# A change to a kernel

A Trainium2 kernel in raw Bass. Each change is traced through the code before it is run; then its result is given, and at the end why.

## The inputs

From the reference program:

~~~python
kernel_name = 'mk_conv_preact_d4_conv_nhwc768_17d6ec'
~~~

The reference program's inputs, by name, type and shape:

~~~text
x: float32 [2, 32, 32, 768]
L0_conv_w_qkv: float32 [1280, 768]
L0_conv_w_out: float32 [768, 768]
L1_conv_qkv_w: float32 [2304, 768]
L1_conv_qkv_b: float32 [2304]
L1_conv_proj_w: float32 [768, 768]
L1_conv_proj_b: float32 [768]
L1_conv_rel_pos_h: float32 [127, 64]
L1_conv_rel_pos_w: float32 [127, 64]
L2_conv_qkv_w: float32 [2304, 768]
L2_conv_qkv_b: float32 [2304]
L2_conv_proj_w: float32 [768, 768]
L2_conv_proj_b: float32 [768]
L3_conv_w_qkv: float32 [768, 2304]
L3_conv_b_qkv: float32 [2304]
L3_conv_w_proj: float32 [768, 768]
L3_conv_b_proj: float32 [768]
L3_conv_rel_pos_h: float32 [63, 64]
L3_conv_rel_pos_w: float32 [63, 64]
~~~

## The kernel

This version passes the check below. Parts that the changes do not touch are left out, as marked.

~~~python
from contextlib import ExitStack
import concourse.bass as bass
from concourse import mybir
F32 = mybir.dt.float32
F32R = mybir.dt.float32r
ALU = mybir.AluOpType
ACT = mybir.ActivationFunctionType
AX = mybir.AxisListType
P = 128
SIDE = 32
TOK = SIDE * SIDE
IMAGES = 2
C = 768
CH = C // P
D = 64
PAIRS = C // (2 * D)
KV_PAIRS0 = 2
GROUPS = 32
PER_GROUP = C // GROUPS
HALF = 512
QT = TOK // P
REL = 2 * SIDE - 1
RPL = 4
KSIZE = 7
# ... lines 25 to 27 left out
def near(t):
    return max(t - 1, 0), min(t + 1, QT - 1) + 1
def steps(kind):
    if kind == 0:
        return [(kt, near(kt)[0] * P, near(kt)[1] * P) for kt in range(QT)]
    return [(kt, q, q + HALF) for kt in range(QT) for q in (0, HALF)]
def value_parts(kind, n):
    kt, lo, hi = steps(kind)[n]
    cuts = [(a, b) for a, b in ((lo, min(hi, HALF)), (max(lo, HALF), hi)) if a < b]
    before = steps(kind)[:n]
    return [(a, b, not any(s[1] < (a // HALF + 1) * HALF and s[2] > a // HALF * HALF for s in before))
            for a, b in cuts]
KV = (KV_PAIRS0, PAIRS)
STEPS = (len(steps(0)), len(steps(1)))
# ... lines 42 to 48 stand in the diff
    "q_ps": (12, 12), "q_act0": (6, 6), "q_act1": (6, 6), "q_dve0": (6, 6), "q_dve1": (6, 6), "bk_ready": (1, 1),
    "relh_ps": (0, 16), "relw_ps": (0, 16), "relh_done": (0, 16), "relw_done": (0, 16),
    "k_ps": (2 * KV[0], 2 * KV[1]), "k_act": (2 * KV[0], 2 * KV[1]), "k_dve": (2 * KV[0], 2 * KV[1]),
    "v_ps": (2 * KV[0], 2 * KV[1]), "v_done": (2 * KV[0], 2 * KV[1]),
# ... lines 53 to 66 stand in the diff
    def at(self, name, local):
        first = START.get(name, 0) + (IMAGES * RAISED[name][0] if self.kind else 0)
        return self.n * RAISED[name][self.kind] + (local + first)
def build(nc, xT_in, wq_in, wk_in, wv_in, wo_in, params_in, bv_in, rel_in, onehot_in, mask_in,
          ident_in, ind_in, indT_in, out):
    with ExitStack() as ctx:
        def sb(name, shape, dt=F32):
            return ctx.enter_context(nc.sbuf_tensor(name, shape, dt))
        def ps(name):
# ... lines 76 to 88 stand in the diff
        wv = sb("wv", [P, CH, P])
        par = sb("par", [P, 3, CH])
# ... lines 91 to 97 stand in the diff
        bst = sb("bst", [P, CH, 2, 6])
        mv = sb("mv", [P, CH, 2])
        gsum = sb("gsum", [GROUPS, 2])
        cmean = sb("cmean", [P, CH])
        dev = sb("dev", [P, CH])
        var = sb("var", [P, CH])
        root = sb("root", [P, CH])
        rstd = sb("rstd", [P, CH])
        newt = sb("newt", [P, CH])
        nshift = sb("nshift", [P, CH])
        maxb, scb, pvb, pjb = ps("maxb"), ps("scb"), ps("pvb"), ps("pjb")
        S = {name: ctx.enter_context(nc.semaphore(name)) for name in RAISED}
        const_in = ctx.enter_context(nc.semaphore("const_in"))
        const_done = ctx.enter_context(nc.semaphore("const_done"))
        x_in = ctx.enter_context(nc.semaphore("x_in"))
        out_done = ctx.enter_context(nc.semaphore("out_done"))
        passed = ctx.enter_context(nc.semaphore("passed"))
        block = ctx.enter_context(nc.Block())
# ... lines 116 to 121 stand in the diff
            with eng.Fori(0, LAYERS - 1) as layer:
                with eng.Fori(0, IMAGES) as b:
                    body(Unit(1, layer * IMAGES + b, b, layer + 1))
        def pairs_of(eng, kind, kv_body, pair_body):
            if kind == 0:
                with eng.Fori(0, KV_PAIRS0) as g:
                    kv_body(g)
                    with eng.Fori(0, PAIRS // KV_PAIRS0) as i:
                        pair_body(g * (PAIRS // KV_PAIRS0) + i, i * KV_PAIRS0 + g)
            else:
                with eng.Fori(0, PAIRS) as p:
                    kv_body(p)
                    pair_body(p, p)
        @block.sync
        def _(sp):
            for dst, src in ((ident[:], ident_in), (ind[:], ind_in), (indT[:], indT_in),
                             (kop[D:P, 0, :], onehot_in), (kop[D:P, 1, :], onehot_in)):
                sp.dma_start(dst, src).then_inc(const_in, 16)
            for b in range(IMAGES):
                for c in range(CH):
                    sp.dma_start(xT[:, c, b * TOK:(b + 1) * TOK],
                                 xT_in[c * P:(c + 1) * P, b * TOK:(b + 1) * TOK]).then_inc(x_in, 16)
            def unit(u):
                for h in range(2):
                    sp.wait_ge(S[f"added{h}"], u.at(f"added{h}", 0))
# ... lines 147 to 154 stand in the diff
                        sp.dma_start(wq[:, slot], src[u.layer, slot]).then_inc(S[f"wq_in{slot}"], 16)
                    with sp.Fori(1, PAIRS // 2) as i:
                        for slot in range(2):
                            sp.wait_ge(S[used], u.at(used, i * 4 + (2 * slot - 2)))
                            sp.dma_start(wq[:, slot], src[u.layer, i * 2 + slot]).then_inc(S[f"wq_in{slot}"], 16)
                in_twos(wq_in, "q_ps", "proj_ps", 0)
                if u.kind:
                    for n in range(SIDE // RPL):
                        if n < 2:
                            sp.wait_ge(S["q_ps"], u.at("q_ps", 12))
                        else:
                            sp.wait_ge(S["relw_ps"], u.at("relw_ps", 2 * n - 2))
                        sp.dma_start(rel_tables(n % 2), rel_in[u.layer - 1, n]).then_inc(S[f"wq_in{n % 2}"], 16)
                with sp.Fori(0, KV[u.kind]) as n:
                    sp.wait_ge(S["k_ps"], u.at("k_ps", n * 2))
                    sp.dma_start(wk[:], wk_in[u.layer, n]).then_inc(S["wk_in"], 16)
                    sp.wait_ge(S["v_ps"], u.at("v_ps", n * 2))
                    sp.dma_start(wv[:], wv_in[u.layer, n]).then_inc(S["wv_in"], 16)
                in_twos(wo_in, "proj_ps", *(("relw_ps", SIDE // 2) if u.kind else ("q_ps", 12)))
            units(sp, unit)
            for h in range(2):
                sp.wait_ge(S[f"added{h}"], START[f"added{h}"] + 6 * LAYERS * IMAGES)
            for c in range(CH):
                sp.dma_start(out[c * P:(c + 1) * P, :], xT[:, c, :]).then_inc(out_done, 16)
            sp.wait_ge(out_done, 16 * CH)
        @block.tensor
        def _(pe):
            for name in LIFTED["pe"]:
                pe.sem_inc(S[name], 1)
            pe.wait_ge(const_in, 16 * 5)
            pe.wait_ge(const_done, 3)
            def groups(u, base, rhs, step):
                pe.wait_ge(S["gn_dve"], u.at("gn_dve", step))
                for c in range(CH):
                    mm = pe.matmul(pjb[0:GROUPS, 0, 0:1], ind[:, c, :], rhs(c), start=(c == 0), stop=(c == CH - 1))
                mm.then_inc(S["gn_pe"], 1)
                pe.wait_ge(S["gn_dve"], u.at("gn_dve", step + 1))
                for c in range(CH):
                    mm = pe.matmul(pjb[:, 1, c:c + 1], indT[:, c * P:(c + 1) * P], gsum[:, base:base + 1],
                                   start=True, stop=True)
                mm.then_inc(S["gn_pe"], 1)
            def project(u, first, rhs, done, freed):
                with pe.Fori(0, PAIRS // 2) as i:
                    for slot in range(2):
                        pe.wait_ge(S[f"wq_in{slot}"], u.at(f"wq_in{slot}", i * 16 + (first + 1) * 16))
                        for h in range(2):
                            freed(h, i * 2 + slot)
                            for c in range(CH):
                                mm = pe.matmul(pjb[:, h, :], wq[:, slot, c, :], rhs(c, h),
                                               start=(c == 0), stop=(c == CH - 1))
                            mm.then_inc(S[done], 1)
            def unit(u):
# ... lines 207 to 209 left out
                pe.sem_inc(passed, 1)
                def q_freed(h, n):
                    pe.wait_ge(S[f"q_act{h}"], u.at(f"q_act{h}", n))
                    pe.wait_ge(S[f"q_dve{h}"], u.at(f"q_dve{h}", n))
# ... lines 214 to 216 left out
                pe.sem_inc(passed, 1)
                if u.kind:
                    rows = qo[:].rearrange("p n (h w) -> p n h w", w=SIDE)
                    for g in range(SIDE // 2):
# ... lines 221 to 225 left out
                        for i in range(2):
                            r = 2 * g + i
                            mm = pe.matmul(scb[0:D, g % 2, i * 192:(i + 1) * 192],
                                           rel_tables(slot)[:, 0, r % RPL, :], rows[:, :, r, :],
                                           start=True, stop=True)
                        mm.then_inc(S["relh_ps"], 1)
                        if g >= 2:
                            pe.wait_ge(S["relw_done"], u.at("relw_done", g - 1))
                        for i in range(2):
                            r = 2 * g + i
                            mm = pe.matmul(maxb[D:P, g % 2, i * 192:(i + 1) * 192],
                                           rel_tables(slot)[:, 1, r % RPL, :], rows[:, :, :, r],
                                           start=True, stop=True)
                        mm.then_inc(S["relw_ps"], 1)
# ... lines 240 to 247 stand in the diff
                                           start=(c == 0), stop=(c == CH - 1))
                        mm.then_inc(S["k_ps"], 1)
                def v_tile(n, t):
                    if t == 0:
                        pe.wait_ge(S["wv_in"], u.at("wv_in", n * 16 + 16))
                    for c in range(CH):
                        mm = pe.matmul(scb[:, t // 4, t % 4 * P:(t % 4 + 1) * P], xn[:, c, t * P:(t + 1) * P],
                                       wv[:, c, :], start=(c == 0), stop=(c == CH - 1))
                    if t % 4 == 3:
                        mm.then_inc(S["v_ps"], 1)
                def max_tile(head, e, t):
                    if t == 0:
                        pe.wait_ge(S["qr_ready"], u.at("qr_ready", head + 1))
                    if u.kind == 0:
                        if t >= 2:
                            pe.wait_ge(S["max_done"], u.at("max_done", head * QT + (t - 1)))
                        lo, hi = near(t)
                        mm = pe.matmul(maxb[:, t % 2, 0:(hi - lo) * P], qr[:, t * P:(t + 1) * P],
                                       kr[:, e, lo * P:hi * P], start=True, stop=True)
                    else:
                        if t >= 1:
                            pe.wait_ge(S["max_done"], u.at("max_done", head * QT + t))
                        for h in range(2):
                            mm = pe.matmul(maxb[:, h, :], qr[:, t * P:(t + 1) * P],
                                           kr[:, e, h * HALF:(h + 1) * HALF], start=True, stop=True)
                    mm.then_inc(S["max_ps"], 1)
                def shift(head):
                    for h in range(2):
# ... lines 276 to 308 stand in the diff
                        pe.wait_ge(S["k_act"], u.at("k_act", n * 2 + h + 1))
                        pe.wait_ge(S["k_dve"], u.at("k_dve", n * 2 + h + 1))
                    if u.kind == 0:
                        pe.wait_ge(S["v_done"], u.at("v_done", n * 2 + 2))
                    pe.sem_inc(passed, 1)
                def pair(n, p):
                    for t in range(QT):
                        max_tile(n * 2, 0, t)
                        if u.kind and t + 2 < QT:
                            v_tile(n, t + 2)
                    shift(n * 2)
                    if u.kind:
                        pe.wait_ge(S["v_done"], u.at("v_done", n * 2 + 2))
# ... lines 322 to 334 stand in the diff
                    pe.wait_ge(S[f"added{h}"], u.at(f"added{h}", n))
                project(u, RAISED["wq_in0"][u.kind] // 16 - 3, lambda c, h: qo[:, c, h * HALF:(h + 1) * HALF], "proj_ps", p_freed)
            units(pe, unit)
        @block.scalar
        def _(act):
            for name in LIFTED["act"]:
                act.sem_inc(S[name], 1)
            def unit(u):
                act.wait_ge(S["gn_dve"], u.at("gn_dve", 9))
                act.activation(root[:], var[:], ACT.Sqrt).then_inc(S["gn_act"], 1)
                act.wait_ge(S["params_in"], u.at("params_in", RAISED["params_in"][u.kind]))
                with act.Fori(0, PAIRS) as p:
                    for h in range(2):
# ... lines 348 to 366 stand in the diff
                    for h in range(2):
                        act.wait_ge(S["k_ps"], u.at("k_ps", n * 2 + h + 1))
                        act.sem_inc(passed, 1)
                        src, cols = pjb[0:D, h, :], slice(h * HALF, (h + 1) * HALF)
                        act.activation(kr[0:D, 0, cols], src, ACT.Identity, bias=bk8[0:D, bass.ds(n, 1)], scale=0.125)
# ... lines 372 to 400 stand in the diff
                b0 = u.image * TOK
                def did(ins, step):
                    ins.then_inc(S["gn_dve"], 1)
                    dve.wait_ge(S["gn_dve"], u.at("gn_dve", step))
                    dve.sem_inc(passed, 1)
                for h in range(2):
                    dve.wait_ge(S[f"added{h}"], u.at(f"added{h}", 0))
                for c in range(CH):
                    for h in range(2):
                        a = dve.bn_stats(bst[:, c, h, :], xT[:, c, bass.ds(b0 + h * HALF, HALF)])
# ... lines 411 to 415 left out
                did(dve.tensor_scalar(gsum[:, 0:1], pjb[0:GROUPS, 0, 0:1], 1.0 / PER_GROUP, None, ALU.mult), 3)
                dve.wait_ge(S["gn_pe"], u.at("gn_pe", 2))
                did(dve.tensor_copy(cmean[:], pjb[:, 1, 0:CH]), 4)
                did(dve.tensor_tensor(dev[:], mv[:, :, 0], cmean[:], ALU.subtract), 5)
                did(dve.tensor_tensor(dev[:], dev[:], dev[:], ALU.mult), 6)
                did(dve.tensor_tensor(dev[:], dev[:], mv[:, :, 1], ALU.add), 7)
                dve.wait_ge(S["gn_pe"], u.at("gn_pe", 3))
                did(dve.tensor_scalar(gsum[:, 1:2], pjb[0:GROUPS, 0, 0:1], 1.0 / PER_GROUP, None, ALU.mult), 8)
                dve.wait_ge(S["gn_pe"], u.at("gn_pe", 4))
                did(dve.tensor_scalar(var[:], pjb[:, 1, 0:CH], GN_EPS, None, ALU.add), 9)
                dve.wait_ge(S["gn_act"], u.at("gn_act", 1))
                did(dve.reciprocal(rstd[:], root[:]), 10)
                did(dve.tensor_tensor(newt[:], rstd[:], rstd[:], ALU.mult), 11)
                did(dve.tensor_tensor(newt[:], newt[:], var[:], ALU.mult), 12)
                did(dve.tensor_scalar(newt[:], newt[:], -0.5, 1.5, ALU.mult, ALU.add), 13)
                did(dve.tensor_tensor(rstd[:], rstd[:], newt[:], ALU.mult), 14)
                did(dve.scalar_tensor_tensor(nshift[:], cmean[:], -1.0, rstd[:], ALU.mult, ALU.mult), 15)
                for c in range(CH):
                    a = dve.tensor_scalar(xn[:, c, :], xT[:, c, bass.ds(b0, TOK)], rstd[:, c:c + 1],
                                          nshift[:, c:c + 1], ALU.mult, ALU.add)
                a.then_inc(S["xn_ready"], 1)
                dve.wait_ge(S["params_in"], u.at("params_in", RAISED["params_in"][u.kind]))
                dve.tensor_scalar(bk8[:], par[:, 1, :], 0.125, None, ALU.mult).then_inc(S["bk_ready"], 1)
                with dve.Fori(0, PAIRS) as p:
# ... lines 440 to 457 stand in the diff
                    dve.wait_ge(S["bk_ready"], u.at("bk_ready", 1))
                    for h in range(2):
                        dve.wait_ge(S["k_ps"], u.at("k_ps", n * 2 + h + 1))
                        src, cols = pjb[D:P, h, :], slice(h * HALF, (h + 1) * HALF)
                        dve.tensor_scalar(kr[0:D, 1, cols], src, 0.125, bk8[D:P, bass.ds(n, 1)], ALU.mult, ALU.add)
# ... lines 463 to 473 stand in the diff
                            dve.wait_ge(S[f"q_act{h}"], u.at(f"q_act{h}", PAIRS))
                            dve.wait_ge(S[f"q_dve{h}"], u.at(f"q_dve{h}", PAIRS))
                        if u.kind:
# ... lines 477 to 485 stand in the diff
                        src = maxb[:, t % 2, 0:(near(t)[1] - near(t)[0]) * P]
                    else:
                        src = maxb[:].rearrange("p a b -> p (a b)")
                    dve.tensor_reduce(negmax[:, e, t:t + 1], src, AX.X, ALU.max, negate=True) \
# ... lines 490 to 513 stand in the diff
                        if u.kind and t == 3:
                            v_read(n, 0)
                    if u.kind:
# ... lines 517 to 535 stand in the diff
                        cols = bass.ds(b0 + h * HALF, HALF)
                        dve.scalar_tensor_tensor(xT[:, c, cols], pjb[:, h, :], par[:, 2, bass.ds(c, 1)],
                                                 xT[:, c, cols], ALU.add, ALU.add).then_inc(S[f"added{h}"], 1)
            units(dve, unit)
        @block.gpsimd
# ... lines 541 to 557 stand in the diff
           ("wv_in", (LAYERS, PAIRS, P, CH, P)), ("wo_in", (LAYERS, PAIRS, P, CH, P)),
           ("params_in", (LAYERS, P, 3, CH)), ("bv_in", (LAYERS, C)), ("rel_in", (LAYERS - 1, SIDE // RPL, P, 2, RPL, D)),
           ("onehot_in", (2 * SIDE, TOK)), ("mask_in", (2 * SIDE, TOK)), ("ident_in", (P, P)),
           ("ind_in", (P, CH, GROUPS)), ("indT_in", (GROUPS, C))]
def lay_out(inputs):
    import numpy as np
    def blocks(w):
        n = w.shape[1] // P
        full = np.zeros((PAIRS, P, CH, P), np.float32)
# ... lines 567 to 576 left out
    def bias(i, part):
        return zero if qkvb[i] is None else qkvb[i][part * C:(part + 1) * C]
# ... lines 579 to 581 left out
    which = np.arange(SIDE)[:, None] - np.arange(SIDE)[None] + SIDE - 1
# ... lines 583 to 590 left out
    def window(at):
        first = np.clip(at - KSIZE // 2, 0, SIDE - KSIZE)[None]
# ... lines 593 to 625 left out
~~~

## The check

Each version is built for the chip and then run in the instruction-level simulator with its race detector on. The run must end, and the outputs must be finite and agree with the reference within bounds. A version can fail by a data race, a semaphore race, a deadlock, NaN or inf, wrong values, a read of memory that it has not written, or a refusal by the build. The simulator fills memory that was never written with NaN and refuses most reads of bytes that still belong to an earlier tile.

## Change 1, to the kernel above

~~~diff
--- before.py
+++ after.py
@@ -42,7 +42,7 @@
 HEADS = 2 * PAIRS
 GN_STEPS = 15
 RAISED = {
-    "params_in": (16 * 2, 16 * 2), "mask_in": (16, 0),
+    "params_in": (16 * 2, 16 * 2), "mask_in": (32, 0),
     "wq_in0": (16 * 6, 16 * 10), "wq_in1": (16 * 6, 16 * 10),
     "wk_in": (16 * KV[0], 16 * KV[1]), "wv_in": (16 * KV[0], 16 * KV[1]),
     "gn_dve": (GN_STEPS, GN_STEPS), "gn_pe": (4, 4), "gn_act": (1, 1), "xn_ready": (1, 1),
@@ -53,14 +53,19 @@
     "qr_ready": (HEADS, HEADS), "max_ps": (QT * HEADS, QT * HEADS), "max_done": (QT * HEADS, QT * HEADS),
     "diag_ready": (2 * HEADS, 2 * HEADS), "shift_ps": (2 * HEADS, 2 * HEADS), "shifted": (HEADS, HEADS),
     "score_ps": (HEADS * STEPS[0], HEADS * STEPS[1]), "exp_done": (HEADS * STEPS[0], HEADS * STEPS[1]),
-    "value_ps": (HEADS * STEPS[0], HEADS * STEPS[1]), "o_act": (HEADS, HEADS), "sum_dve": (HEADS, HEADS),
-    "recip_done": (4 * PAIRS, 4 * PAIRS), "norm_done": (4 * PAIRS, 4 * PAIRS),
+    "value_ps": (HEADS * STEPS[0], HEADS * STEPS[1]), "o_act": (HEADS, HEADS), "o_dve": (HEADS, HEADS), "sum_act": (HEADS, HEADS),
+    "qf_act": (HEADS, HEADS), "high_done": (HEADS * STEPS[0], HEADS * STEPS[1]),
+    "low_done": (HEADS * STEPS[0], HEADS * STEPS[1]),
+    "tallied": (HEADS * STEPS[0], HEADS * (STEPS[1] - 2)), "sum_ps": (HEADS, HEADS),
+    "v_step": (4 * KV[0], 4 * KV[1]), "recip_done": (4 * PAIRS, 4 * PAIRS), "norm_done": (4 * PAIRS, 4 * PAIRS),
     "proj_ps": (12, 12), "added0": (6, 6), "added1": (6, 6),
 }
-LIFTED = {"pe": ("k_ps", "v_ps", "proj_ps", "shift_ps"), "act": ("q_act0", "q_act1", "o_act"),
-          "dve": ("q_dve0", "q_dve1", "sum_dve", "added0", "added1")}
+LIFTED = {"pe": ("k_ps", "v_ps", "proj_ps", "shift_ps", "sum_ps"), "act": ("q_act0", "q_act1", "o_act", "sum_act"),
+          "dve": ("q_dve0", "q_dve1", "v_done", "o_dve", "added0", "added1")}
 START = {name: 1 for names in LIFTED.values() for name in names}
+SHIFT_AT = QT + 2
 NP = 3
+TALLIES = tuple(RAISED["tallied"][k] // HEADS for k in range(2))
 class Unit:
     def __init__(self, kind, n, image, layer):
         self.kind, self.n, self.image, self.layer = kind, n, image, layer
@@ -76,13 +81,18 @@
             return ctx.enter_context(nc.psum_tensor(name, [P, 2, HALF], F32))
         xT = sb("xT", [P, CH, IMAGES * TOK])
         xn = sb("xn", [P, CH, TOK])
-        qop = sb("qop", [P, HEADS, TOK])
+        relp = sb("relp", [P, PAIRS, TOK])
+        qf = sb("qf", [P, 2, TOK])
         qo = sb("qo", [P, PAIRS, TOK])
         kop = sb("kop", [P, 2, TOK])
         kr = sb("kr", [P, 2, TOK], F32R)
         qr = sb("qr", [P, TOK], F32R)
-        vop = sb("vop", [P, QT, 2, P])
+        vop = sb("vop", [P, QT, 2, 2, D], F32R)
+        vraw = sb("vraw", [P, 4, 2, D])
         probs = sb("probs", [P, NP, HALF])
+        high = sb("high", [P, 2, HALF], F32R)
+        low = sb("low", [P, 2, HALF], F32R)
+        tally = sb("tally", [P, TOK])
         diag = sb("diag", [P, 2, HALF], F32R)
         wq = sb("wq", [P, 2, CH, P])
         wk = sb("wk", [P, CH, P])
@@ -91,7 +101,8 @@
         bk8 = sb("bk8", [P, PAIRS])
         bv = sb("bv", [P, C])
         ident = sb("ident", [P, P])
-        ones = sb("ones", [P, P], F32R)
+        ones = sb("ones", [P, P])
+        ones_r = sb("ones_r", [P, P], F32R)
         ind = sb("ind", [P, CH, GROUPS])
         indT = sb("indT", [GROUPS, C])
         negmax = sb("negmax", [P, 2, QT])
@@ -116,6 +127,9 @@
         def rel_tables(slot):
             flat = wq[:, slot].rearrange("p c o -> p (c o)")[:, 0:2 * RPL * D]
             return flat.rearrange("p (a r k) -> p a r k", a=2, r=RPL)
+        def raw(kind, s):
+            _, lo, hi = steps(kind)[s]
+            return tally[:, lo:hi] if kind and s < 2 else probs[:, s % NP, 0:hi - lo]
         def units(eng, body):
             with eng.Fori(0, IMAGES) as b:
                 body(Unit(0, b, b, 0))
@@ -147,8 +161,9 @@
                 sp.dma_start(par[:], params_in[u.layer]).then_inc(S["params_in"], 16)
                 sp.dma_start(bv[:], bv_in[u.layer].partition_broadcast(P)).then_inc(S["params_in"], 16)
                 if u.kind == 0:
-                    for_all = mask_in.unsqueeze(1).to_broadcast([D, HEADS, TOK])
-                    sp.dma_start(qop[D:P, :, :], for_all).then_inc(S["mask_in"], 16)
+                    for e in range(2):
+                        for_all = mask_in.unsqueeze(1).to_broadcast([D, PAIRS, TOK])
+                        sp.dma_start(relp[e * D:(e + 1) * D, :, :], for_all).then_inc(S["mask_in"], 16)
                 def in_twos(src, used, before, all_before):
                     for slot in range(2):
                         sp.wait_ge(S[before], u.at(before, all_before))
@@ -240,8 +255,9 @@
                     pe.wait_ge(S["relh_done"], u.at("relh_done", 16))
                     pe.wait_ge(S["relw_done"], u.at("relw_done", 16))
                     pe.sem_inc(passed, 1)
-                def k_proj(n):
+                def k_proj(n, heads):
                     pe.wait_ge(S["wk_in"], u.at("wk_in", n * 16 + 16))
+                    pe.wait_ge(S["sum_act"], u.at("sum_act", heads))
                     for h in range(2):
                         for c in range(CH):
                             mm = pe.matmul(pjb[:, h, :], wk[:, c, :], xn[:, c, h * HALF:(h + 1) * HALF],
@@ -276,33 +292,45 @@
                         pe.wait_ge(S["diag_ready"], u.at("diag_ready", head * 2 + h + 1))
                         if h == 0:
                             pe.wait_ge(S["max_done"], u.at("max_done", head * QT + QT))
-                        pe.matmul(maxb[:, h, :], ones[:], diag[:, h, :], start=True, stop=True) \
+                        pe.matmul(maxb[:, h, :], ones_r[:], diag[:, h, :], start=True, stop=True) \
                             .then_inc(S["shift_ps"], 1)
                 def values(head, e, n):
-                    pe.wait_ge(S["exp_done"], u.at("exp_done", head * STEPS[u.kind] + n + 1))
-                    if n == 0:
-                        pe.wait_ge(S["o_act"], u.at("o_act", head))
-                        pe.wait_ge(S["sum_dve"], u.at("sum_dve", head))
+                    done = head * STEPS[u.kind] + n + 1
                     kt, lo, _ = steps(u.kind)[n]
-                    for a, b, first in value_parts(u.kind, n):
-                        mm = pe.matmul(pvb[:, a // HALF, a % HALF:(b - 1) % HALF + 1], vop[:, kt, e, :],
-                                       probs[:, n % NP, a - lo:b - lo], start=first, stop=True,
-                                       skip_group_check=True)
+                    for part, buf in (("high_done", high), ("low_done", low)):
+                        pe.wait_ge(S[part], u.at(part, done))
+                        if n == 0 and buf is high:
+                            pe.wait_ge(S["o_act"], u.at("o_act", head))
+                            pe.wait_ge(S["o_dve"], u.at("o_dve", head))
+                        for a, b, first in value_parts(u.kind, n):
+                            mm = pe.matmul(pvb[:, a // HALF, a % HALF:(b - 1) % HALF + 1],
+                                           vop[:, kt, e].rearrange("p a d -> p (a d)"),
+                                           buf[:, n % 2, a - lo:b - lo], start=first and buf is high, stop=True,
+                                           skip_group_check=True)
                     mm.then_inc(S["value_ps"], 1)
+                def row_sums(head):
+                    pe.wait_ge(S["tallied"], u.at("tallied", (head + 1) * TALLIES[u.kind]))
+                    pe.wait_ge(S["sum_act"], u.at("sum_act", head))
+                    for h in range(2):
+                        mm = pe.matmul(pjb[:, h, :], ones[:], tally[:, h * HALF:(h + 1) * HALF],
+                                       start=True, stop=True)
+                    mm.then_inc(S["sum_ps"], 1)
                 def attend(head, e, pair, beside):
                     pe.wait_ge(S["shifted"], u.at("shifted", head + 1))
+                    pe.wait_ge(S["qf_act"], u.at("qf_act", head + 1))
                     for n, (kt, lo, hi) in enumerate(steps(u.kind)):
                         if n >= 2:
-                            pe.wait_ge(S["exp_done"], u.at("exp_done", head * STEPS[u.kind] + (n - 1)))
+                            pe.wait_ge(S["high_done"], u.at("high_done", head * STEPS[u.kind] + (n - 1)))
                         pe.matmul(scb[:, n % 2, 0:hi - lo], kop[:, e, kt * P:(kt + 1) * P],
-                                  qop[:, pair * 2 + e, lo:hi], start=True, stop=True) \
-                            .then_inc(S["score_ps"], 1)
-                        if n:
-                            values(head, e, n - 1)
+                                  qf[:, e, lo:hi], start=True, stop=True).then_inc(S["score_ps"], 1)
+                        if n >= 2:
+                            values(head, e, n - 2)
                         beside(n)
+                    values(head, e, STEPS[u.kind] - 2)
                     values(head, e, STEPS[u.kind] - 1)
+                    row_sums(head)
                 def kv(n):
-                    k_proj(n)
+                    k_proj(n, n * (HEADS // KV[u.kind]))
                     for t in range(2 if u.kind else QT):
                         v_tile(n, t)
                     for h in range(2):
@@ -322,13 +350,14 @@
                     def next_head(step):
                         if step < QT:
                             max_tile(n * 2 + 1, 1, step)
-                        elif step == QT + 3:
+                        elif step == SHIFT_AT:
                             shift(n * 2 + 1)
                     attend(n * 2, 0, p, next_head)
                     if u.kind == 0:
                         shift(n * 2 + 1)
                     attend(n * 2 + 1, 1, p, lambda step: None)
                 pairs_of(pe, u.kind, kv, pair)
+                pe.wait_ge(S["sum_act"], u.at("sum_act", HEADS))
                 pe.wait_ge(S["norm_done"], u.at("norm_done", 4 * PAIRS))
                 pe.sem_inc(passed, 1)
                 def p_freed(h, n):
@@ -348,19 +377,17 @@
                         act.wait_ge(S["q_ps"], u.at("q_ps", p * 2 + h + 1))
                         act.sem_inc(passed, 1)
                         src, cols = pjb[0:D, h, :], slice(h * HALF, (h + 1) * HALF)
-                        if u.kind:
-                            act.activation(qo[0:D, p, cols], src, ACT.Identity, bias=par[0:D, 0, bass.ds(p, 1)])
-                        act.activation(qop[0:D, p * 2, cols], src, ACT.Identity,
+                        act.activation(qo[0:D, p, cols], src, ACT.Identity,
                                        bias=par[0:D, 0, bass.ds(p, 1)]).then_inc(S[f"q_act{h}"], 1)
                 act.wait_ge(S["bk_ready"], u.at("bk_ready", 1))
                 if u.kind:
-                    heads = qop[:].rearrange("r (p e) (h w) -> r p e h w", e=2, w=SIDE)
+                    rows = relp[:].rearrange("r p (h w) -> r p h w", w=SIDE)
                     for g in range(SIDE // 2):
                         act.wait_ge(S["relh_ps"], u.at("relh_ps", g + 1))
                         for e in range(2):
                             src = scb[e * SIDE:(e + 1) * SIDE, g % 2, 0:2 * 192].rearrange(
                                 "k (i p w) -> k i p w", i=2, w=SIDE)
-                            dst = heads[D:D + SIDE, :, e, 2 * g:2 * g + 2, :].rearrange("k p i w -> k i p w")
+                            dst = rows[e * D:e * D + SIDE, :, 2 * g:2 * g + 2, :].rearrange("k p i w -> k i p w")
                             a = act.activation(dst, src, ACT.Copy)
                         a.then_inc(S["relh_done"], 1)
                 def kv(n):
@@ -372,29 +399,53 @@
                         act.activation(kop[0:D, 0, cols], src, ACT.Identity, bias=bk8[0:D, bass.ds(n, 1)],
                                        scale=0.125).then_inc(S["k_act"], 1)
                 def pair(n, p):
+                    for h in range(2):
+                        act.wait_ge(S[f"q_dve{h}"], u.at(f"q_dve{h}", PAIRS))
+                    if u.kind:
+                        act.wait_ge(S["relw_done"], u.at("relw_done", 16))
+                    else:
+                        act.wait_ge(S["mask_in"], u.at("mask_in", 32))
+                    act.sem_inc(passed, 1)
                     for e in range(2):
+                        act.activation(qf[0:D, e, :], qo[e * D:(e + 1) * D, p, :], ACT.Copy)
+                        act.activation(qf[D + SIDE:P, e, :], relp[e * D + SIDE:(e + 1) * D, p, :],
+                                       ACT.Copy).then_inc(S["qf_act"], 1)
+                    for e in range(2):
+                        head = n * 2 + e
                         for s, (kt, lo, hi) in enumerate(steps(u.kind)):
-                            done = (n * 2 + e) * STEPS[u.kind] + s
+                            done = head * STEPS[u.kind] + s
                             act.wait_ge(S["score_ps"], u.at("score_ps", done + 1))
-                            if s >= NP:
-                                act.wait_ge(S["value_ps"], u.at("value_ps", done - (NP - 1)))
-                            act.activation(probs[:, s % NP, 0:hi - lo], scb[:, s % 2, 0:hi - lo],
-                                           ACT.Exp).then_inc(S["exp_done"], 1)
-                        act.wait_ge(S["value_ps"], u.at("value_ps", (n * 2 + e + 1) * STEPS[u.kind]))
+                            if s == 0:
+                                act.wait_ge(S["sum_ps"], u.at("sum_ps", head))
+                            if s >= 5 - 2 * (u.kind == 0):
+                                act.wait_ge(S["low_done"], u.at("low_done", done - 2))
+                                act.wait_ge(S["tallied"], u.at("tallied", head * TALLIES[u.kind]
+                                                               + (s - 2 - 2 * u.kind)))
+                            act.activation(raw(u.kind, s), scb[:, s % 2, 0:hi - lo], ACT.Exp) \
+                                .then_inc(S["exp_done"], 1)
+                            if s >= 2:
+                                act.wait_ge(S["value_ps"], u.at("value_ps", done - 1))
+                            act.activation(high[:, s % 2, 0:hi - lo], scb[:, s % 2, 0:hi - lo],
+                                           ACT.Exp).then_inc(S["high_done"], 1)
+                        act.wait_ge(S["value_ps"], u.at("value_ps", (head + 1) * STEPS[u.kind]))
                         act.sem_inc(passed, 1)
                         act.activation(qo[e * D:(e + 1) * D, p, :].rearrange("p (a b) -> p a b", a=2),
                                        pvb[0:D, :, :], ACT.Copy).then_inc(S["o_act"], 1)
+                        act.wait_ge(S["sum_ps"], u.at("sum_ps", head + 1))
+                        act.sem_inc(passed, 1)
+                        act.activation(relp[e * D:(e + 1) * D, p, :].rearrange("p (a b) -> p a b", a=2),
+                                       pjb[e * D:(e + 1) * D, :, :], ACT.Copy).then_inc(S["sum_act"], 1)
                 pairs_of(act, u.kind, kv, pair)
             units(act, unit)
         @block.vector
         def _(dve):
             for name in LIFTED["dve"]:
                 dve.sem_inc(S[name], 1)
-            dve.memset(vop[:], 1.0).then_inc(const_done, 1)
+            dve.memset(ones[:], 1.0).then_inc(const_done, 1)
             dve.wait_ge(const_in, 16 * 5)
             dve.tensor_copy(kr[D:P, :, :], kop[D:P, :, :]).then_inc(const_done, 1)
             dve.wait_ge(const_done, 2)
-            dve.tensor_copy(ones[:], vop[:, 0, 0, :]).then_inc(const_done, 1)
+            dve.tensor_copy(ones_r[:], ones[:]).then_inc(const_done, 1)
             dve.wait_ge(const_done, 3)
             dve.wait_ge(x_in, 16 * CH * IMAGES)
             def unit(u):
@@ -440,18 +491,16 @@
                     for h in range(2):
                         dve.wait_ge(S["q_ps"], u.at("q_ps", p * 2 + h + 1))
                         src, cols = pjb[D:P, h, :], slice(h * HALF, (h + 1) * HALF)
-                        if u.kind:
-                            dve.tensor_scalar(qo[D:P, p, cols], src, par[D:P, 0, bass.ds(p, 1)], None, ALU.add)
-                        dve.tensor_scalar(qop[0:D, p * 2 + 1, cols], src, par[D:P, 0, bass.ds(p, 1)], None,
+                        dve.tensor_scalar(qo[D:P, p, cols], src, par[D:P, 0, bass.ds(p, 1)], None,
                                           ALU.add).then_inc(S[f"q_dve{h}"], 1)
                 if u.kind:
-                    heads = qop[:].rearrange("r (p e) (h w) -> r p e h w", e=2, w=SIDE)
+                    rows = relp[:].rearrange("r p (h w) -> r p h w", w=SIDE)
                     for g in range(SIDE // 2):
                         dve.wait_ge(S["relw_ps"], u.at("relw_ps", g + 1))
                         for e in range(2):
                             src = maxb[D + e * SIDE:D + (e + 1) * SIDE, g % 2, 0:2 * 192].rearrange(
                                 "k (i p h) -> k i p h", i=2, h=SIDE)
-                            dst = heads[D + SIDE:P, :, e, :, 2 * g:2 * g + 2].rearrange("k p h i -> k i p h")
+                            dst = rows[e * D + SIDE:(e + 1) * D, :, :, 2 * g:2 * g + 2].rearrange("k p h i -> k i p h")
                             a = dve.tensor_copy(dst, src)
                         a.then_inc(S["relw_done"], 1)
                 def k_read(n):
@@ -463,11 +512,17 @@
                         dve.tensor_scalar(kop[0:D, 1, cols], src, 0.125, bk8[D:P, bass.ds(n, 1)], ALU.mult,
                                           ALU.add).then_inc(S["k_dve"], 1)
                 def v_read(n, g):
+                    dve.wait_ge(S["v_done"], u.at("v_done", n * 2 + g))
                     dve.wait_ge(S["v_ps"], u.at("v_ps", n * 2 + g + 1))
                     bias = bv[:, bass.ds(n * P, P)].rearrange("p (e d) -> p e d", e=2).unsqueeze(1)
-                    dve.tensor_tensor(vop[:, 4 * g:4 * g + 4, :, 0:D],
-                                      scb[:, g, :].rearrange("p (t e d) -> p t e d", t=4, e=2),
-                                      bias.to_broadcast([P, 4, 2, D]), ALU.add).then_inc(S["v_done"], 1)
+                    dve.tensor_tensor(vraw[:], scb[:, g, :].rearrange("p (t e d) -> p t e d", t=4, e=2),
+                                      bias.to_broadcast([P, 4, 2, D]), ALU.add).then_inc(S["v_step"], 1)
+                    dve.wait_ge(S["v_step"], u.at("v_step", n * 4 + 2 * g + 1))
+                    dve.sem_inc(passed, 1)
+                    rounded, rest = vop[:, 4 * g:4 * g + 4, :, 0, :], vop[:, 4 * g:4 * g + 4, :, 1, :]
+                    dve.tensor_copy(rounded, vraw[:]).then_inc(S["v_step"], 1)
+                    dve.wait_ge(S["v_step"], u.at("v_step", n * 4 + 2 * g + 2))
+                    dve.tensor_tensor(rest, vraw[:], rounded.bitcast(F32), ALU.subtract).then_inc(S["v_done"], 1)
                 def round_q(head, e, p):
                     if e == 0:
                         for h in range(2):
@@ -477,9 +532,10 @@
                             dve.wait_ge(S["relh_done"], u.at("relh_done", 16))
                             dve.wait_ge(S["relw_done"], u.at("relw_done", 16))
                         else:
-                            dve.wait_ge(S["mask_in"], u.at("mask_in", 16))
+                            dve.wait_ge(S["mask_in"], u.at("mask_in", 32))
                         dve.sem_inc(passed, 1)
-                    dve.tensor_copy(qr[:], qop[:, p * 2 + e, :]).then_inc(S["qr_ready"], 1)
+                    dve.tensor_copy(qr[0:D, :], qo[e * D:(e + 1) * D, p, :])
+                    dve.tensor_copy(qr[D:P, :], relp[e * D:(e + 1) * D, p, :]).then_inc(S["qr_ready"], 1)
                 def reduce(head, e, t):
                     dve.wait_ge(S["max_ps"], u.at("max_ps", head * QT + t + 1))
                     if u.kind == 0:
@@ -490,24 +546,33 @@
                         .then_inc(S["max_done"], 1)
                 def shift(head, e, p):
                     dve.wait_ge(S["shift_ps"], u.at("shift_ps", head * 2 + 2))
-                    rows = qop[D:D + SIDE, p * 2 + e, :].rearrange("p (a b) -> p a b", a=2)
-                    dve.tensor_tensor(rows, maxb[D:D + SIDE, :, :], rows, ALU.add).then_inc(S["shifted"], 1)
-                def sums(head, e, p):
-                    dve.wait_ge(S["value_ps"], u.at("value_ps", (head + 1) * STEPS[u.kind]))
-                    dve.sem_inc(passed, 1)
-                    dve.tensor_copy(qop[e * D:(e + 1) * D, p * 2, :].rearrange("p (a b) -> p a b", a=2),
-                                    pvb[D:P, :, :]).then_inc(S["sum_dve"], 1)
+                    rows, terms = (x.rearrange("p (a b) -> p a b", a=2)
+                                   for x in (qf[D:D + SIDE, e, :], relp[e * D:e * D + SIDE, p, :]))
+                    dve.tensor_tensor(rows, maxb[D:D + SIDE, :, :], terms, ALU.add).then_inc(S["shifted"], 1)
+                def split(head, s):
+                    done = head * STEPS[u.kind] + s
+                    _, lo, hi = steps(u.kind)[s]
+                    dve.wait_ge(S["high_done"], u.at("high_done", done + 1))
+                    if s >= 2:
+                        dve.wait_ge(S["value_ps"], u.at("value_ps", done - 1))
+                    dve.tensor_tensor(low[:, s % 2, 0:hi - lo], raw(u.kind, s),
+                                      high[:, s % 2, 0:hi - lo].bitcast(F32), ALU.subtract) \
+                        .then_inc(S["low_done"], 1)
+                def add_low(head, e, p):
+                    dve.wait_ge(S["o_act"], u.at("o_act", head + 1))
+                    o = qo[e * D:(e + 1) * D, p, :].rearrange("p (a b) -> p a b", a=2)
+                    dve.tensor_tensor(o, pvb[D:P, :, :], o, ALU.add).then_inc(S["o_dve"], 1)
                 def divide(n, p, part):
                     if part == 0:
-                        dve.wait_ge(S["sum_dve"], u.at("sum_dve", n * 2 + 2))
-                        dve.wait_ge(S["o_act"], u.at("o_act", n * 2 + 2))
+                        dve.wait_ge(S["o_dve"], u.at("o_dve", n * 2 + 2))
+                        dve.wait_ge(S["sum_act"], u.at("sum_act", n * 2 + 2))
                         dve.sem_inc(passed, 1)
                     cols = slice(part * (TOK // 4), (part + 1) * (TOK // 4))
-                    dve.reciprocal(qop[:, p * 2, cols], qop[:, p * 2, cols]).then_inc(S["recip_done"], 1)
+                    dve.reciprocal(relp[:, p, cols], relp[:, p, cols]).then_inc(S["recip_done"], 1)
                     dve.wait_ge(S["recip_done"], u.at("recip_done", n * 4 + part + 1))
-                    dve.tensor_tensor(qo[:, p, cols], qo[:, p, cols], qop[:, p * 2, cols], ALU.mult) \
+                    dve.tensor_tensor(qo[:, p, cols], qo[:, p, cols], relp[:, p, cols], ALU.mult) \
                         .then_inc(S["norm_done"], 1)
-                def pair(n, p):
+                def pair(n, p, before=None):
                     round_q(n * 2, 0, p)
                     for t in range(QT):
                         reduce(n * 2, 0, t)
@@ -517,19 +582,41 @@
                         v_read(n, 1)
                     shift(n * 2, 0, p)
                     round_q(n * 2 + 1, 1, p)
-                    for t in range(QT):
-                        reduce(n * 2 + 1, 1, t)
-                    shift(n * 2 + 1, 1, p)
-                    sums(n * 2, 0, p)
-                    sums(n * 2 + 1, 1, p)
-                    for part in range(4):
-                        divide(n, p, part)
+                    last = STEPS[u.kind] - 1
+                    for s in range(last + 1):
+                        split(n * 2, s)
+                        if s < QT:
+                            reduce(n * 2 + 1, 1, s)
+                        if s == SHIFT_AT + 1:
+                            shift(n * 2 + 1, 1, p)
+                    if u.kind == 0:
+                        add_low(n * 2, 0, p)
+                        shift(n * 2 + 1, 1, p)
+                    else:
+                        add_low(n * 2, 0, p)
+                    for s in range(last + 1):
+                        split(n * 2 + 1, s)
+                        if before is not None and s % 4 == 3:
+                            divide(n - 1, before, s // 4)
+                    add_low(n * 2 + 1, 1, p)
+                    if u.kind == 0:
+                        for part in range(4):
+                            divide(n, p, part)
                 def kv(n):
                     k_read(n)
                     if u.kind == 0:
                         v_read(n, 0)
                         v_read(n, 1)
-                pairs_of(dve, u.kind, kv, pair)
+                if u.kind == 0:
+                    pairs_of(dve, 0, kv, pair)
+                else:
+                    kv(0)
+                    pair(0, 0)
+                    with dve.Fori(1, PAIRS) as n:
+                        kv(n)
+                        pair(n, n, before=n - 1)
+                    for part in range(4):
+                        divide(PAIRS - 1, PAIRS - 1, part)
                 with dve.Fori(0, CH) as c:
                     for h in range(2):
                         dve.wait_ge(S["proj_ps"], u.at("proj_ps", c * 2 + h + 1))
@@ -541,17 +628,45 @@
         def _(pool):
             pool.wait_ge(const_in, 16 * 5)
             def unit(u):
+                def diagonals(head, e, h):
+                    pool.wait_ge(S["max_done"], u.at("max_done", head * QT + 4 * h + 4))
+                    pool.wait_ge(S["shift_ps"], u.at("shift_ps", head * 2))
+                    pool.tensor_tensor(
+                        diag[:, h, :].rearrange("p (t q) -> p t q", t=4),
+                        ident[:].unsqueeze(1).to_broadcast([P, 4, P]),
+                        negmax[:, e, 4 * h:4 * h + 4].unsqueeze(2).to_broadcast([P, 4, P]),
+                        ALU.mult).then_inc(S["diag_ready"], 1)
+                def add_up(head, s):
+                    done = head * STEPS[u.kind] + s
+                    kt, lo, hi = steps(u.kind)[s]
+                    if u.kind and s < 2:
+                        return
+                    pool.wait_ge(S["exp_done"], u.at("exp_done", done + 1))
+                    if u.kind and s < 4:
+                        pool.wait_ge(S["low_done"], u.at("low_done", done - 1))
+                    if s > 2 * u.kind:
+                        pool.wait_ge(S["tallied"], u.at("tallied", head * TALLIES[u.kind] + (s - 2 * u.kind)))
+                    known = hi if u.kind else max(near(kt - 1)[1] * P if kt else 0, lo)
+                    src = probs[:, s % NP, :]
+                    if known < hi:
+                        pool.sem_inc(passed, 1)
+                        a = pool.tensor_copy(tally[:, known:hi], src[:, known - lo:hi - lo])
+                    if known > lo:
+                        a = pool.tensor_tensor(tally[:, lo:known], tally[:, lo:known], src[:, 0:known - lo], ALU.add)
+                    a.then_inc(S["tallied"], 1)
                 def pair(n, p):
-                    for e in range(2):
-                        for h in range(2):
-                            head = n * 2 + e
-                            pool.wait_ge(S["max_done"], u.at("max_done", head * QT + 4 * h + 4))
-                            pool.wait_ge(S["shift_ps"], u.at("shift_ps", head * 2))
-                            pool.tensor_tensor(
-                                diag[:, h, :].rearrange("p (t q) -> p t q", t=4),
-                                ident[:].unsqueeze(1).to_broadcast([P, 4, P]),
-                                negmax[:, e, 4 * h:4 * h + 4].unsqueeze(2).to_broadcast([P, 4, P]),
-                                ALU.mult).then_inc(S["diag_ready"], 1)
+                    for h in range(2):
+                        diagonals(n * 2, 0, h)
+                    for s in range(STEPS[u.kind]):
+                        add_up(n * 2, s)
+                        if s == 5:
+                            diagonals(n * 2 + 1, 1, 0)
+                        if s == SHIFT_AT - 1:
+                            diagonals(n * 2 + 1, 1, 1)
+                    if u.kind == 0:
+                        diagonals(n * 2 + 1, 1, 1)
+                    for s in range(STEPS[u.kind]):
+                        add_up(n * 2 + 1, s)
                 pairs_of(pool, u.kind, lambda n: None, pair)
             units(pool, unit)
 _SHAPES = [("xT_in", (C, IMAGES * TOK)), ("wq_in", (LAYERS, PAIRS, P, CH, P)), ("wk_in", (LAYERS, PAIRS, P, CH, P)),
~~~

### Trace

1. Hunks in order.
- `RAISED`, `LIFTED`: `mask_in` 32; new semaphores `o_dve`, `sum_act`, `qf_act`, `high_done`, `low_done`, `tallied`, `sum_ps`, `v_step`; `sum_ps`, `sum_act`, `v_done`, `o_dve` start at 1; `SHIFT_AT` 10; `TALLIES` (8, 14).
- Buffers: `qop` goes; `relp`, `qf`, `vraw`, `high`, `low`, `tally`, `ones_r` come; `vop` becomes F32R.
- `raw`: `tally` for kind 1, s < 2, else `probs`.
- SP: two mask DMAs into `relp`.
- PE: `k_proj` waits `sum_act`; `shift` uses `ones_r`; `values` runs `high`, then `low`, two steps behind; `row_sums` writes `pjb`; scores read `qf`.
- ACT: q only into `qo`; relh into `relp`; `qf` copies; two Exp per step; sums copied from `pjb` to `relp`.
- DVE: `ones` memset; q, relw; `v_read` in three steps; `round_q`, `shift`, `split`, `add_low`, `divide`; new `pair` order.
- Pool: `diagonals`, `add_up`.

2. Space, KiB per partition. Removed: `qop` 48. Added: `relp` 24, `qf` 8, `vraw` 2, `high` 4, `low` 4, `tally` 4, `ones_r` 0.5, sum 46.5. `vop` stays 8×2×2×64×4 = 8 KiB. The total shrinks by 1.5 KiB.

3. Operands. F32R tiles are written by ACT and DVE only, as destinations. `shift` and `add_low` take one PSUM input (`maxb`, `pvb`) and one SBUF input, so the same-start rule for two SBUF inputs does not apply. `split`, `v_read` and the Pool adds have both SBUF inputs at partition 0. Both value operands are F32R; both `row_sums` operands are F32. Nothing printed is illegal.

4. Counts, kind 1 (STEPS 16). `add_up` returns for s < 2, so 14 increments per head, matching `HEADS * (STEPS[1] - 2)`. Pool s=3 waits `tallied` head×14+1 (step 2 done), s=15 waits +13. ACT s=5 overwrites `probs` slot 2 after `low_done` done−2 (step 2 split) and `tallied` +1 (step 2 added). Kind 0: s=3 waits `low_done` done−2 and `tallied` head×8+1, step 0. Both close.

5. Lifted values. `at` adds 1 for lifted names, so `sum_ps` at `head` needs head sums, and head+1 needs this one. `v_done` at n×2+g passes at once for n=g=0; PE's n×2+2 needs both reads. `k_proj` kind 0, n=1 waits `sum_act` at 6: heads 0 to 5 were copied out of `pjb`. Kind 1 waits at 2n. `pjb` is handed over correctly; the out projection has `sum_act` at HEADS.

6. Deadlock, kind 1, head 0 with `next_head`. PE step n: score n needs `high_done` n−1 (ACT finished step n−2); `values(n-2)` needs split n−2; `max_tile` t=n needs `max_done` for t−1, which DVE gives after split n−1, needing only score n−1. ACT `high` at s needs `value_ps` done−1 (values s−2, issued in PE step s just after score s, needing split s−2). PE `shift` at step 10 needs `diag_ready` h=1, after Pool `add_up` 9, needing exp 9: available. DVE `shift` follows split 11, after PE step 10. No cycle. Kind 0 (STEPS 8): `SHIFT_AT` is never reached; Pool issues h=1 after the loop, PE shifts after `row_sums`, DVE runs `add_low` (needs `o_act`, which needs only `value_ps`) then `shift`. `qr_ready`: `round_q` of head 1 follows `shift_ps`, so the max matmuls of head 0 are done. That chain also ends.

7. `tally`. ACT's first write per head waits `sum_ps` at head, so the previous `row_sums` has read it. Kind 0: Pool's copy follows `exp_done`, which carries that wait. kt=0: known 0, copy 0:256. kt=1: known 256, copy 256:384, add 0:256. kt=2: range 128:512, known 384. kt=7: range 768:1024, known 1024, add only. Kind 1 s=2 adds to 0:512 after `low_done` done−1 = 1, split 0 having read `raw` there. s=3 waits 2. Copy and add in one step are disjoint, same partitions per core. Sums are right.

8. `pvb`. ACT reads `pvb[0:D]`, DVE `pvb[D:P]` after `o_act` head+1; next head's first value matmul waits both `o_act` and `o_dve`. `start=first and buf is high` clears a bank once. Kind 0, n=0 writes 0:256; `low` adds; n=1 overwrites 256:384 where bits are clear. Rows 0:64 hold rounded V times p, rows 64:128 the rest; their sum is right.

9. `qf`. ACT's `pair` opens with `act.activation(qf[0:D, e, :], qo[e * D:(e + 1) * D, p, :], ACT.Copy)`. Overwrite of the previous pair: ACT waited `score_ps` for every step. Rows 64:96 are DVE's, disjoint from ACT's 96:128. DVE `shift` of head e follows `add_low` of the earlier pair, hence its scores. That side is ordered.

10. What orders the ACT read of `qo[0:D, p]` after ACT's own write in the q loop, which increments `q_act{h}`? The new waits are `q_dve{h}`, then `relw_done` or `mask_in`; no `q_act` wait is on ACT itself. The Trainium skill, VectorE: DVE Perf Modes, warns that a same-engine read-after-write needs a semaphore. An indirect chain: PE's `q_freed` waits `q_act{h}` at n before `q_ps`, covering pairs below n. First trip, kind 0, p = 0: DVE's last q write follows `q_ps` 12, which follows `q_act` for pairs 0 to 4, so p=0 is ordered. The order of p is 0, 2, 4, 1, 3, 5. For p=5, DVE's `round_q` waited `q_act{h}` at PAIRS in the first pair, and ACT has since waited `score_ps`, which follows `shifted`. The chain closes it. ACT's `k_ps` wait adds cover if lines 214 to 216 wait the q reads; they are left out.

11. `relp`. ACT reads only rows e×D+32 onward (DVE's relw or mask), covered by its waits. ACT's sum write to `relp[e*D:(e+1)*D, p]` must follow DVE's `shift` and `round_q` reads: `sum_ps` follows scores, which follow `shifted`. Its own `qf` read is covered through `qf_act`. Next unit's mask DMA follows `added{h}`, after `proj_ps`, after `norm_done`. ACT's `o_act` write to `qo` follows the same chain.

12. `high`, `low`, `scb`. Score n overwrites bank n%2 after `high_done` n−1, the second Exp of step n−2; the first Exp precedes it in ACT's strict FIFO queue. For n=0,1 of head e=1: PE's final `values` waited `high_done` of the last step. `split` waits `high_done` and not `exp_done`, yet reads `raw`, written by the earlier Exp on the same queue: the later completion covers it. For s < 2, `low` overwrite follows `high_done`, after ACT's `value_ps` wait at the head's end. `probs` at small s of a new head: `sum_ps` covers `tallied`, `value_ps` covers splits. Kind 1 s=2,3,4 first use slots 2,0,1.

13. `vraw`, `vop`. `v_read` chains by `v_step` and `v_done`. Overwrite of `vop` follows `v_ps`, issued on PE after the earlier values. Kind 1 `scb` bank 0 read at t=3 while PE fills bank 1. Deferred `divide(n-1)` waits `o_dve`, `sum_act` at (n−1)×2+2 and touches pair n−1 only; `norm_done` totals 24.

14. No fault is established. The riskiest new access is ACT's copy from `qo` into `qf`, closed by `q_dve{h}` at PAIRS through `q_freed`, and later by `score_ps`. Residual risk lies in the build's handling of F32R operands. The forecast is a pass.

Verdict before the run: it passes the check (chance of passing: 62 in 100).

### Result

The version passed the check.

## Why change 1 passed

A near version failed with a data race:

~~~text
RaceCondition: Single-core race (core 0)
WRITE(vraw) without proper synchronization with prior op READ(vraw) which is DVE instruction #60, but this WRITE is only synchronized with DVE instructions through #59.
Prior Instruction I-3251 : DVE TensorTensor wait:S[v_step]>=R[DVE_tmp_3248] out=[dt.float32r@vop_set+64:[[2048, 128], [128, 8], [1, 64]]] in=[dt.float32@vraw_set:[[512, 128], [1, 512]], dt.float32@vop_set:[[2048, 128], [128, 8], [1, 64]]] op=AluOpType.subtract  update:S[v_done]++1
[cut]
~~~

From that version to this one:

~~~diff
--- before.py
+++ after.py
@@ -62,5 +62,5 @@
 }
 LIFTED = {"pe": ("k_ps", "v_ps", "proj_ps", "shift_ps", "sum_ps"), "act": ("q_act0", "q_act1", "o_act", "sum_act"),
-          "dve": ("q_dve0", "q_dve1", "o_dve", "added0", "added1")}
+          "dve": ("q_dve0", "q_dve1", "v_done", "o_dve", "added0", "added1")}
 START = {name: 1 for names in LIFTED.values() for name in names}
 SHIFT_AT = QT + 2
@@ -513,4 +513,5 @@
                                           ALU.add).then_inc(S["k_dve"], 1)
                 def v_read(n, g):
+                    dve.wait_ge(S["v_done"], u.at("v_done", n * 2 + g))
                     dve.wait_ge(S["v_ps"], u.at("v_ps", n * 2 + g + 1))
                     bias = bv[:, bass.ds(n * P, P)].rearrange("p (e d) -> p e d", e=2).unsqueeze(1)
@@ -649,4 +650,5 @@
                     src = probs[:, s % NP, :]
                     if known < hi:
+                        pool.sem_inc(passed, 1)
                         a = pool.tensor_copy(tally[:, known:hi], src[:, known - lo:hi - lo])
                     if known > lo:
~~~

The tightest place is the new staging tile `vraw`, which every `v_read` reuses on VectorE. Each call writes it with the bias add, reads it in `dve.tensor_copy(rounded, vraw[:])`, and reads it again in the subtract that ends in `.then_inc(S["v_done"], 1)`. The next call writes `vraw` again; in kind 0, `v_read(n, 1)` follows `v_read(n, 0)` directly.

The near version's message names that pair: a write of `vraw` against I-3251, the subtract with `update:S[v_done]++1`, DVE instruction #60, while the write was synchronized only through #59, likely the copy covered by the `v_step` wait.

The passing version adds `dve.wait_ge(S["v_done"], u.at("v_done", n * 2 + g))` and lists `v_done` in `LIFTED["dve"]`. The semaphore starts at 1 and `at` adds 1, so in the first unit n=0, g=0 waits for 1 and passes at once, and g=1 waits for 2, the first subtract's completion. PE's wait at `n * 2 + 2` still needs both subtracts.

The rule comes from the message: program order on VectorE does not order a write after an earlier read; a semaphore wait does. The Trainium skill, VectorE: DVE Perf Modes, measures stale data for a same-engine read after a write and does not say the same of a write after a read, so harm on the chip is not run. The earlier kernel had no `vraw`.

The trace in hindsight. Step 13 decided it, with "`v_read` chains by `v_step` and `v_done`", backed by the lifted count in step 5; it did not spell out the write of `vraw` over the subtract's read, and step 14 ranked another access as riskiest.

Step 3 is false in "`split`, `v_read` and the Pool adds have both SBUF inputs": the first add in `v_read` reads `scb`, which is PSUM. Step 3 is also false in "F32R tiles are written by ACT and DVE only": `diag` is F32R and Pool writes it. Step 6 is false in "needing only score n−1": from s = 2 on, the split also waits `value_ps`, here for values n−3, which PE issued one step earlier, so its finding of no cycle stands.

Step 10 leaned partly on left-out lines. The result settles the F32R build doubt.

To carry over. When a change adds a scratch tile that one engine reuses from call to call, check that a wait or an explicit drain which covers the previous call's last read, such as a wait on the semaphore raised by that read, comes before the next call's first write, and recount the start value so that the first trip passes. A wait on an earlier instruction of the chain does not cover the last reader.
